# A change to a kernel

A Trainium2 kernel in Tile for eight cores. Each change is traced through the code before it is run; then its result is given, and at the end why.

## The inputs

From the reference program:

~~~python
kernel_name = 'mk_xattn_ffn_d1_seqx_r2_f5041a'
~~~

The reference program's inputs, by name, type and shape, before any split over the cores:

~~~text
x: bfloat16 [64, 512, 512]
ctx_1024: bfloat16 [64, 77, 512]
L0_xattn_Wq: bfloat16 [512, 16, 32]
L0_xattn_Wk: bfloat16 [512, 4, 32]
L0_xattn_Wv: bfloat16 [512, 4, 32]
L0_xattn_Wo: bfloat16 [32, 512]
L0_ffn_weight: bfloat16 [512, 512]
L0_ffn_bias: bfloat16 [512]
~~~

## The kernel

This version passes the check below.

~~~python
import numpy as np
import ml_dtypes
from contextlib import ExitStack
from concourse import mybir, bass
from concourse.libnrt import get_dma_mask_from_physical, PhysicalAddress, logical_to_physical_core_id
F = mybir.ActivationFunctionType
A = mybir.AluOpType
AX = mybir.AxisListType
E = mybir.EngineType
bf = mybir.dt.bfloat16
f16 = mybir.dt.float16
f32 = mybir.dt.float32
NB = 8
NSLOT = 5
NTOK = 77
OFF = 1536.0
CRED = 2
NPIECE = [4, 4, 4, 2, 1]
RD_LO, RD_HI = 1e-18, 1e18
LN127 = float(np.log(127.0))
def input_shard_spec():
    return {
        "x": (("core_a", "core_b", "hbm"), None, None),
        "ctx_1024": (("core_a", "core_b", "hbm"), None, None),
    }
def _tables():
    d = 32
    inv = 1.0 / 10000.0 ** (np.arange(0, d, 2, dtype=np.float32) / d)
    def tab(pos):
        ang = pos[None, :].astype(np.float32) * inv[:, None].astype(np.float32)
        ang = np.repeat(ang, 2, axis=0)
        ang = np.tile(ang, (4, 1))
        return np.cos(ang).astype(np.float32), np.sin(ang).astype(np.float32)
    pos = np.array([4 * p + j for j in range(4) for p in range(128)])
    cq, sq = tab(pos)
    ck, sk = tab(np.arange(NTOK))
    return np.concatenate([cq, sq], 1), np.concatenate([ck, sk], 1)
def kernel(tc, ins, outs):
    nc = tc.nc
    out = outs[0]
    x, ctx = ins["x"], ins["ctx_1024"]
    Wq, Wk, Wv, Wo = (ins["L0_xattn_" + n] for n in ("Wq", "Wk", "Wv", "Wo"))
    Wf, bias_in = ins["L0_ffn_weight"], ins["L0_ffn_bias"]
    V, S_, T, G, SY = nc.vector, nc.scalar, nc.tensor, nc.gpsimd, nc.sync
    tq, tk = _tables()
    d_tq = nc.inline_tensor(tq.astype(ml_dtypes.bfloat16), name="d_tq")
    d_tk = nc.inline_tensor(tk, name="d_tk")
    d_idb = nc.inline_tensor(np.eye(128, dtype=ml_dtypes.bfloat16), name="d_idb")
    d_id = nc.inline_tensor(np.eye(128, dtype=np.float32), name="d_id")
    inv_sqrt = 1.0 / np.sqrt(32.0)
    nc.scalar.preload_act_table_set("natural_log_exp_and_others")
    with ExitStack() as es:
        cp = es.enter_context(tc.sbuf_pool(name="c", bufs=1))
        pp = es.enter_context(tc.psum_pool(name="ps", bufs=1))
        p1s = es.enter_context(ExitStack())
        p1 = p1s.enter_context(tc.sbuf_pool(name="p1", bufs=1))
        wp = p1s.enter_context(tc.sbuf_pool(name="w", bufs=2))
        def aux(shape, dt=f32):
            return pp.tile(shape, dt, tag="fill", name="aux", bufs=1)
        def ps(shape, dt=f32, tag="ps"):
            return pp.tile(shape, dt, tag=tag, name="ps", bufs=2)
        xts = {}
        def load_x(b):
            t = wp.tile([128, 4, 512], bf, name="xin", bufs=9)
            SY.dma_start(out=t[:], in_=x[b].rearrange("(p j) e -> p j e", j=4))
            xts[b] = t
        idb = cp.tile([128, 128], bf, name="idb")
        SY.dma_start(out=idb[:], in_=d_idb[:, :])
        load_x(0)
        ctxs = p1.tile([128, 5, 512], bf, name="ctxs")
        cf = ctx.rearrange("b a e -> (b a) e")
        SY.dma_start(out=ctxs[:, 0:3, :], in_=cf[0:384].rearrange("(t p) e -> p t e", p=128))
        wk = p1.tile([128, 4, 4, 32], bf, name="wk")
        SY.dma_start(out=wk[:], in_=Wk.rearrange("(c p) h d -> p c h d", p=128))
        wq = p1.tile([128, 4, 4, 4, 32], bf, name="wq")
        SY.dma_start(out=wq[:].rearrange("p c k g d -> p c (k g d)"),
                     in_=Wq.rearrange("(c p) h d -> p c (h d)", p=128))
        tabk = p1.tile([128, 2, NTOK], f32, name="tabk")
        SY.dma_start(out=tabk[:].rearrange("p a n -> p (a n)"), in_=d_tk[:, :])
        tabb = p1.tile([128, 2, 512], bf, name="tabb")
        SY.dma_start(out=tabb[:].rearrange("p a n -> p (a n)"), in_=d_tq[:, :])
        load_x(1)
        wv = p1.tile([128, 4, 128], bf, name="wv")
        SY.dma_start(out=wv[:], in_=Wv.rearrange("(c p) h d -> p c (h d)", p=128))
        wo = p1.tile([128, 512], bf, name="wo")
        for h in range(4):
            SY.dma_start(out=wo[32 * h:32 * h + 32, :], in_=Wo[:, :])
        load_x(2)
        SY.dma_start(out=ctxs[:, 3, :], in_=cf[384:512])
        SY.dma_start(out=ctxs[0:104, 4, :], in_=cf[512:616])
        for b in range(3, NB):
            load_x(b)
        wfl = wp.tile([128, 4, 512], bf, tag="xin", name="wf", bufs=9)
        SY.dma_start(out=wfl[:], in_=Wf.rearrange("(c p) k -> p c k", p=128))
        idf = cp.tile([128, 128], f32, name="idf")
        SY.dma_start(out=idf[:], in_=d_id[:, :])
        lrow = cp.tile([97, 128], bf, name="lrow")
        rrow = cp.tile([97, 512], bf, name="rrow")
        G.memset(lrow[:], 0.0)
        G.memset(rrow[:], 0.0)
        G.memset(lrow[0:1, :], OFF)
        G.memset(lrow[32:33, :], OFF)
        SY.dma_start(out=rrow[64:65, :], in_=bias_in.rearrange("(o n) -> o n", o=1))
        eps = cp.tile([128, 1], f32, name="eps")
        offt = cp.tile([128, 1], f32, name="offt")
        zero = cp.tile([128, 1], f32, name="zero")
        V.memset(zero[:], 0.0)
        idh = cp.tile([128, 128], f16, name="idh")
        G.tensor_copy(idh[:], idf[:])
        ones = cp.tile([128, 128], f32, name="ones")
        G.memset(ones[:], 1.0)
        v1 = p1.tile([NTOK, NB, 4, 33], bf, name="v1")
        G.memset(v1[:, :, :, 32:33], 1.0)
        wkp = p1.tile([128, 4, 4, 16, 2], bf, name="wkp")
        wkv = wk[:].rearrange("p c h (i t) -> p (c h i) t", t=2)
        wkpv = wkp[:].rearrange("p c h i t -> p (c h i) t")
        wqa = p1.tile([128, 4, 4, 32], f32, name="wqa")
        wqb = p1.tile([128, 4, 4, 32], f32, name="wqb")
        wqs = p1.tile([128, 4, 128], bf, name="wqs")
        xhall = cp.tile([128, NB, 4, 512], bf, name="xh")
        xh = [xhall[:, b] for b in range(NB)]
        mv = cp.tile([128, NB, 4, 2], f32, name="mv")
        lnv = cp.tile([128, NB, 4], f32, name="lnv")
        rstd = cp.tile([128, NB, 4], f32, name="rstd")
        negm = p1.tile([128, NB, 4], f32, name="negm")
        def bn(b, j):
            st = wp.tile([128, 6], f32, name="st", bufs=8)
            V.bn_stats(st[:], xts[b][:, j, :])
            V.bn_aggr(mv[:, b, j, :], st[:])
        def rstd_(b, part=False):
            with tc.high_priority(offset=300):
                rstd__(b, part)
        def rstd__(b, part):
            S_.activation(lnv[:, b, :], mv[:, b, :, 1], F.Ln, bias=eps[:])
            S_.activation(rstd[:, b, :], lnv[:, b, :], F.Exp, scale=-0.5)
            n = 2 if part else 4
            V.tensor_scalar(negm[:, b, 0:n], mv[:, b, 0:n, 0], -1.0, None, A.mult)
        nmrs = cp.tile([128, NB, 4], f32, name="nmrs")
        def nmr_(b):
            V.tensor_tensor(nmrs[:, b, :], negm[:, b, :], rstd[:, b, :], A.mult)
        s12 = cp.tile([128, NB, 2, 4], f32, name="s12")
        def act_mean(b, js):
            for j in js:
                jk = wp.tile([128, 512], bf, name="jk", bufs=2)
                S_.activation(jk[:], xts[b][:, j, :], F.Identity, accum_out=s12[:, b, 0, j:j + 1])
            sl = slice(js[0], js[-1] + 1)
            V.tensor_scalar(mv[:, b, sl, 0], s12[:, b, 0, sl], 1.0 / 512, None, A.mult)
            V.tensor_scalar(negm[:, b, sl], s12[:, b, 0, sl], -1.0 / 512, None, A.mult)
        def act_var(b, js):
            for j in js:
                jk = wp.tile([128, 512], bf, name="jk", bufs=2)
                S_.activation(jk[:], xts[b][:, j, :], F.Square, bias=negm[:, b, j:j + 1], accum_out=s12[:, b, 1, j:j + 1])
            sl = slice(js[0], js[-1] + 1)
            V.tensor_scalar(mv[:, b, sl, 1], s12[:, b, 1, sl], 1.0 / 512, None, A.mult)
        def xhat(b, j, eng):
            if eng is S_:
                S_.activation(xh[b][:, j, :], xts[b][:, j, :], F.Identity, bias=nmrs[:, b, j:j + 1], scale=rstd[:, b, j:j + 1])
                return
            eng.tensor_scalar(xh[b][:, j, :], xts[b][:, j, :], negm[:, b, j:j + 1], rstd[:, b, j:j + 1], A.add, A.mult)
        ctxT = [p1.tile([128, 4, 384], bf, name="ctxT0"), p1.tile([128, 4, 308], bf, name="ctxT1")]
        kcall = p1.tile([128, 2, 308], bf, name="kc")
        kc = [kcall[:, hf, :] for hf in range(2)]
        ksall = p1.tile([128, 2, 308], bf, name="ks")
        ks = [ksall[:, hf, :] for hf in range(2)]
        ck = tabk[:, 0:1, :].broadcast_to([128, 4, NTOK])
        sk = tabk[:, 1:2, :].broadcast_to([128, 4, NTOK])
        wkpf = wkp[:].rearrange("p c h i t -> p c (h i t)")
        wkf = wk[:].rearrange("p c h d -> p c (h d)")
        def ctx_T(hf, cs_):
            for c in cs_:
                if hf == 0:
                    pt = ps([128, 384], bf)
                    for t in range(3):
                        T.transpose(pt[:, 128 * t:128 * t + 128], ctxs[:, t, 128 * c:128 * c + 128], idb[:])
                    S_.copy(ctxT[0][:, c, :], pt[:])
                else:
                    pt = aux([128, 2, 128], bf)
                    T.transpose(pt[:, 0, :], ctxs[:, 3, 128 * c:128 * c + 128], idb[:])
                    T.transpose(pt[:, 1, 0:104], ctxs[0:104, 4, 128 * c:128 * c + 128], idb[0:104, 0:104])
                    G.tensor_copy(ctxT[1][:, c, 0:76], ctxT[0][:, c, 308:384])
                    V.tensor_copy(ctxT[1][:, c, 76:308], pt[:].rearrange("p u t -> p (u t)")[:, 0:232])
        kts = {}
        def kproj_mm(hf, u):
            if u == 0:
                t1 = wp.tile([128, 4, 4, NTOK], bf, name="kt", bufs=1)
                kts[hf] = t1
            w_ = (wkf, wkpf)[u]
            kp = aux([128, 4, NTOK])
            for c in range(4):
                T.matmul(kp[:].rearrange("p b a -> p (b a)"), w_[:, c, :], ctxT[hf][:, c, 0:308], start=c == 0, stop=c == 3)
            kts[hf, u] = kp
        def kproj_rope(hf, u):
            kp, t1 = kts[hf, u], kts[hf]
            if hf == 1:
                kb = wp.tile([128, 4, NTOK], bf, name="kb", bufs=2)
                S_.copy(kb[:], kp[:])
                G.tensor_tensor(t1[:, 2 * u], kb[:], ck, A.mult)
                G.tensor_tensor(t1[:, 2 * u + 1], kb[:], sk, A.mult)
                if u == 1:
                    G.tensor_tensor(kc[hf].rearrange("p (b a) -> p b a", b=4), t1[:, 0], t1[:, 3], A.add)
                    G.tensor_tensor(ks[hf].rearrange("p (b a) -> p b a", b=4), t1[:, 1], t1[:, 2], A.subtract)
                return
            V.tensor_tensor(t1[:, 2 * u], kp[:], ck, A.mult)
            V.tensor_tensor(t1[:, 2 * u + 1], kp[:], sk, A.mult)
            if u == 1:
                V.tensor_tensor(kc[hf].rearrange("p (b a) -> p b a", b=4), t1[:, 0], t1[:, 3], A.add)
                V.tensor_tensor(ks[hf].rearrange("p (b a) -> p b a", b=4), t1[:, 1], t1[:, 2], A.subtract)
        def vproj(hf):
            vp = aux([NTOK, 4, 128])
            for bb in range(4):
                for c in range(4):
                    T.matmul(vp[:, bb, :], ctxT[hf][:, c, NTOK * bb:NTOK * bb + NTOK], wv[:, c, :], start=c == 0, stop=c == 3)
            S_.copy(v1[:, 4 * hf:4 * hf + 4, :, 0:32], vp[:].rearrange("p b (h d) -> p b h d", h=4))
        wbar4 = cp.tile([128, 1], bf, name="wbar4")
        woc = cp.tile([128, 512], bf, name="woc")
        def out_proj():
            wosum = p1.tile([128, 1], f32, name="wosum")
            wbar = p1.tile([128, 1], f32, name="wbar")
            S_.activation(woc[:], wo[:], F.Identity, accum_out=wosum[:])
            V.tensor_scalar(wbar[:], wosum[:], -0.25 / 512, None, A.mult)
            V.tensor_scalar(wbar4[:], wosum[:], 0.25 / 512, None, A.mult)
            S_.activation(woc[:], wo[:], F.Identity, bias=wbar[:], scale=0.25)
        oTall = cp.tile([128, NB, 512], bf, name="oT")
        oT = [oTall[:, b] for b in range(NB)]
        ymax = cp.tile([128, NB * 4], f32, name="ymax")
        ssq = cp.tile([128, NB * 4], f32, name="ssq")
        mu = cp.tile([128, NB, 4], f32, name="mu")
        def ymm(b, j, tag="y"):
            yp = pp.tile([128, 512], f32, tag=tag, name="yp", bufs=2)
            T.matmul(yp[:], idb[:], xh[b][:, j, :], start=True, stop=False)
            T.matmul(yp[:], oT[b][:, 128 * j:128 * j + 128], woc[:], start=False, stop=True)
            return yp
        st_ = {"wf": wfl}
        def filler(src, n):
            fill = aux([128, 256])
            with tc.high_priority(offset=-100000):
                for _ in range(n):
                    T.matmul(fill[:], idb[:], src, start=True, stop=True)
        def x_T(b, jj):
            if jj == 0:
                xT = wp.tile([128, 4, 4, 128], bf, name="xT", bufs=3)
                st_["xT", b] = xT
            pt = ps([128, 2, 4, 128], bf)
            for u in range(2):
                for c in range(4):
                    T.transpose(pt[:, u, c, :], xh[b][:, 2 * jj + u, 128 * c:128 * c + 128], idb[:])
            st_["xTp", b, jj] = pt
        def x_ev(b, jj, eng):
            pt, xT = st_["xTp", b, jj], st_["xT", b]
            dst = xT[:, :, 2 * jj:2 * jj + 2, :].rearrange("p c u t -> p u c t")
            if eng is S_:
                S_.copy(dst, pt[:])
            else:
                V.tensor_copy(dst, pt[:])
        def q_mm(b):
            xT = st_["xT", b]
            qp = ps([128, 512])
            for c in range(4):
                T.matmul(qp[:], wqs[:, c, :], xT[:, c].rearrange("p j t -> p (j t)"), start=c == 0, stop=c == 3)
            st_["qp", b] = qp
        def q_ev(b):
            qb = wp.tile([128, 512], bf, name="qb")
            S_.copy(qb[:], st_["qp", b][:])
            st_["qb", b] = qb
        def rope(b, eng):
            src = st_["qb", b] if ("qb", b) in st_ else st_["qp", b]
            qc = wp.tile([128, 512], bf, name="qc", bufs=3)
            qs = wp.tile([128, 512], bf, name="qs", bufs=3)
            eng.tensor_tensor(qc[:], src[:], tabb[:, 0, :], A.mult)
            eng.tensor_tensor(qs[:], src[:], tabb[:, 1, :], A.mult)
            st_["q", b] = (qc, qs)
        def score(b, hh):
            if hh == 0:
                P = wp.tile([NTOK, 4, 512], bf, name="P", bufs=3)
                st_["P", b] = P
            P = st_["P", b]
            qc, qs = st_["q", b]
            ksl = slice(NTOK * (b % 4), NTOK * (b % 4) + NTOK)
            sps = {}
            for h in hh, hh + 1:
                sp = sps[h] = pp.tile([NTOK, 512], f32, tag="s", name="sp", bufs=2)
                T.matmul(sp[:], kc[b // 4][32 * h:32 * h + 32, ksl], qc[32 * h:32 * h + 32, :], start=True, stop=False)
            for h in hh, hh + 1:
                T.matmul(sps[h][:], ks[b // 4][32 * h:32 * h + 32, ksl], qs[32 * h:32 * h + 32, :], start=False, stop=True)
            st_["sps", b, hh] = sps
        def expo(b, h):
            S_.activation(st_["P", b][:, h, :], st_["sps", b, h // 2 * 2][h][:], F.Exp, scale=inv_sqrt)
        def attv(b, k, tag="av", bufs=1):
            P = st_["P", b]
            if k == 0:
                ot = wp.tile([128, 4, 128], bf, name="ot")
                st_["ot", b] = ot
            ot = st_["ot", b]
            av = pp.tile([128, 8, 33], f32, tag=tag, name="av", bufs=bufs)
            for j in range(2):
                for h in range(4):
                    T.matmul(av[:, 4 * j + h, :], P[:, h, 256 * k + 128 * j:256 * k + 128 * j + 128], v1[:, b, h, :], start=True, stop=True)
            st_["av", b, k] = av
        rdall = p1.tile([128, NB, 4, 4], f32, name="rdall")
        def norm(b, k):
            for _ in norm_steps(b, k):
                pass
        def o_T(b):
            op = ps([128, 512], bf)
            for j in range(4):
                T.transpose(op[:, 128 * j:128 * j + 128], st_["ot", b][:, j, :], idb[:])
            st_["op", b] = op
        def oT_ev(b):
            V.tensor_copy(oT[b], st_["op", b][:])
        def ystat(b, j, tag="y"):
            if j == 0:
                y2 = wp.tile([128, 4, 512], bf, name="y2", bufs=3)
                st_["y2", b] = y2
            st_["yp", b, j] = ymm(b, j, tag)
        def ysq(b, j):
            S_.activation(st_["y2", b][:, j, :], st_["yp", b, j][:], F.Square, accum_out=ssq[:, 4 * b + j:4 * b + j + 1])
        def ytree(b, part=2):
            y2 = st_["y2", b]
            for n in (256, 128, 64, 32)[:1] if part == 0 else (128, 64, 32) if part == 1 else (256, 128, 64, 32):
                V.tensor_tensor(y2[:, :, 0:n], y2[:, :, 0:n], y2[:, :, n:2 * n], A.max)
            if part > 0:
                V.tensor_reduce(ymax[:, 4 * b:4 * b + 4], y2[:, :, 0:32], AX.X, A.max)
        def norm_steps(b, k):
            av, ot = st_["av", b, k], st_["ot", b]
            rd = rdall[:, b, 2 * k:2 * k + 2, :]
            V.reciprocal(rd.rearrange("p u h -> p (u h)"), av[:, :, 32])
            yield
            rd2 = wp.tile([128, 2, 4], f32, name="rd2")
            V.tensor_tensor(rd2[:], rd, rstd[:, b, 2 * k:2 * k + 2].unsqueeze(2).broadcast_to([128, 2, 4]), A.mult)
            yield
            V.tensor_tensor(ot[:, 2 * k:2 * k + 2, :].rearrange("p u (h d) -> p (u h) d", h=4), av[:, :, 0:32],
                            rd2[:].rearrange("p u h -> p (u h)").unsqueeze(2).broadcast_to([128, 8, 32]), A.mult)
            yield
        def omean(b):
            mp = aux([128, 4])
            for j in range(4):
                T.matmul(mp[:, j:j + 1], oT[b][:, 128 * j:128 * j + 128], wbar4[:], start=True, stop=True)
            S_.copy(mu[:, b, :], mp[:])
        chk = p1.tile([128, NB, 16], f32, name="chk")
        ok = p1.tile([128, 2], f32, name="ok")
        def guard(b0, b1, k):
            r = rdall[:, b0:b1].rearrange("p b u h -> p b (u h)")
            V.tensor_scalar(chk[:, b0:b1], r, RD_LO, None, A.is_ge)
            V.scalar_tensor_tensor(chk[:, b0:b1], r, RD_HI, chk[:, b0:b1], A.is_le, A.mult)
            V.tensor_reduce(ok[:, k:k + 1], chk[:, b0:b1], AX.XY, A.min)
        def guard_flag():
            ok1 = p1.tile([128, 1], f32, name="ok1")
            V.tensor_tensor(ok1[:], ok[:, 0:1], ok[:, 1:2], A.mult)
            fp_ = aux([1, 128])
            T.transpose(fp_[:], ok1[:], idf[:])
            flag = p1.tile([1, 1], mybir.dt.int32, name="flag")
            V.tensor_reduce(flag[:], fp_[:], AX.X, A.min)
            return flag
        def exact():
            with tc.For_i(0, NB) as b:
                xs = wp.tile([128, 1, 4, 512], bf, tag="xT", name="xs", bufs=3)
                V.tensor_copy(xs[:], xhall[:, bass.ds(b, 1)])
                kx = wp.tile([128, 2, 1, NTOK], bf, name="kx", bufs=1)
                for u, kk in enumerate((kcall, ksall)):
                    V.tensor_copy(kx[:, u], kk[:].rearrange("p h (b a) -> p (h b) a", a=NTOK)[:, bass.ds(b, 1), :])
                vx = wp.tile([NTOK, 1, 4, 33], bf, name="vx", bufs=1)
                V.tensor_copy(vx[:], v1[:, bass.ds(b, 1)])
                rx = wp.tile([128, 1, 4], f32, name="rx", bufs=1)
                V.tensor_copy(rx[:], rstd[:, bass.ds(b, 1), :])
                xT = wp.tile([128, 4, 4, 128], bf, tag="xT", name="xTe", bufs=3)
                for j in range(4):
                    pt = ps([128, 4, 128], bf)
                    for c in range(4):
                        T.transpose(pt[:, c, :], xs[:, 0, j, 128 * c:128 * c + 128], idb[:])
                    V.tensor_copy(xT[:, :, j, :], pt[:])
                qp = ps([128, 512])
                for c in range(4):
                    T.matmul(qp[:], wqs[:, c, :], xT[:, c].rearrange("p j t -> p (j t)"), start=c == 0, stop=c == 3)
                qb = wp.tile([128, 512], bf, tag="qb", name="qbe", bufs=2)
                S_.copy(qb[:], qp[:])
                qr = wp.tile([128, 2, 512], bf, name="qre", bufs=1)
                for u in 0, 1:
                    V.tensor_tensor(qr[:, u, :], qb[:], tabb[:, u, :], A.mult)
                P = wp.tile([NTOK, 4, 512], bf, tag="P", name="Pe", bufs=3)
                ot = wp.tile([128, 4, 128], bf, tag="ot", name="ote", bufs=2)
                for j in range(4):
                    jt = slice(128 * j, 128 * j + 128)
                    pe = wp.tile([128, 4, NTOK], bf, name="pe", bufs=1)
                    for h in range(4):
                        hs_ = slice(32 * h, 32 * h + 32)
                        sp = pp.tile([128, NTOK], f32, tag="s", name="se", bufs=2)
                        for u in 0, 1:
                            T.matmul(sp[:], qr[hs_, u, jt], kx[hs_, u, 0, :], start=u == 0, stop=u == 1)
                        rm = wp.tile([128, 1], f32, name="rm")
                        V.tensor_reduce(rm[:], sp[:], AX.X, A.max)
                        df = wp.tile([128, NTOK], f32, name="df")
                        V.tensor_scalar(df[:], sp[:], rm[:], None, A.subtract)
                        S_.activation(pe[:, h, :], df[:], F.Exp, scale=inv_sqrt)
                    pt = ps([NTOK, 4, 128], bf)
                    for h in range(4):
                        T.transpose(pt[:, h, :], pe[:, h, :], idb[:])
                    V.tensor_copy(P[:, :, jt], pt[:])
                    av = pp.tile([128, 4, 33], f32, tag="av", name="ave", bufs=1)
                    for h in range(4):
                        T.matmul(av[:, h, :], P[:, h, jt], vx[:, 0, h, :], start=True, stop=True)
                    rd = wp.tile([128, 4], f32, name="rde")
                    V.reciprocal(rd[:], av[:, :, 32])
                    V.tensor_scalar(rd[:], rd[:], rx[:, 0, j:j + 1], None, A.mult)
                    V.tensor_tensor(ot[:, j, :].rearrange("p (h d) -> p h d", h=4), av[:, :, 0:32],
                                    rd[:].unsqueeze(2).broadcast_to([128, 4, 32]), A.mult)
                op = ps([128, 512], bf)
                for j in range(4):
                    T.transpose(op[:, 128 * j:128 * j + 128], ot[:, j, :], idb[:])
                os_ = wp.tile([128, 1, 512], bf, name="ose", bufs=1)
                V.tensor_copy(os_[:, 0, :], op[:])
                V.tensor_copy(oTall[:, bass.ds(b, 1), :], os_[:])
                sy = wp.tile([128, 3, 1, 4], f32, name="sye", bufs=1)
                y2 = wp.tile([128, 512], bf, tag="jk", name="y2e", bufs=2)
                mp = aux([128, 4])
                for j in range(4):
                    yp = pp.tile([128, 512], f32, tag="y", name="ype", bufs=2)
                    T.matmul(yp[:], idb[:], xs[:, 0, j, :], start=True, stop=False)
                    T.matmul(yp[:], os_[:, 0, 128 * j:128 * j + 128], woc[:], start=False, stop=True)
                    S_.activation(y2[:], yp[:], F.Square, accum_out=sy[:, 1, 0, j:j + 1])
                    V.tensor_reduce(sy[:, 0, 0, j:j + 1], y2[:], AX.X, A.max)
                    T.matmul(mp[:, j:j + 1], os_[:, 0, 128 * j:128 * j + 128], wbar4[:], start=True, stop=True)
                V.tensor_copy(sy[:, 2, 0, :], mp[:])
                V.tensor_copy(ymax[:, bass.ds(b * 4, 4)], sy[:, 0, 0, :])
                V.tensor_copy(ssq[:, bass.ds(b * 4, 4)], sy[:, 1, 0, :])
                V.tensor_copy(mu[:, bass.ds(b, 1), :], sy[:, 2])
        wt = cp.tile([128, 4, 512], bf, name="wt")
        ws = cp.tile([128, 1], f32, name="ws")
        rws = cp.tile([128, 1], f32, name="rws")
        wff = {}
        def ffn_a():
            wab = p1.tile([128, 512], bf, name="wab")
            acc = p1.tile([128, 4], f32, name="acc")
            wff["acc"] = acc
            for k in range(4):
                S_.activation(wab[:], st_["wf"][:, k, :], F.Abs, accum_out=acc[:, k:k + 1])
        def ffn_b():
            acc1 = p1.tile([128, 1], f32, name="acc1")
            V.tensor_reduce(acc1[:], wff["acc"][:], AX.X, A.add)
            sp = aux([128, 1])
            T.matmul(sp[:], ones[:], acc1[:], start=True, stop=True)
            V.tensor_scalar(ws[:], sp[:], 1.0 / 262144, None, A.mult)
            V.reciprocal(rws[:], ws[:])
            thr = p1.tile([128, 2], f32, name="thr")
            V.tensor_scalar(thr[:, 0:1], ws[:], 0.5, None, A.mult)
            V.tensor_scalar(thr[:, 1:2], ws[:], -0.5, None, A.mult)
            wff["thr"] = thr
            wff["ta"] = p1.tile([128, 4, 512], bf, name="ta")
            wff["tb"] = p1.tile([128, 4, 512], bf, name="tb")
        def ffn_c(k):
            ta, tb, thr = wff["ta"], wff["tb"], wff["thr"]
            (V if k > 0 else G).tensor_scalar(ta[:, k, :], st_["wf"][:, k, :], thr[:, 0:1], None, A.is_gt)
            (V if k > 0 else G).tensor_scalar(tb[:, k, :], st_["wf"][:, k, :], thr[:, 1:2], None, A.is_lt)
            (V if k > 0 else G).tensor_tensor(ta[:, k, :], ta[:, k, :], tb[:, k, :], A.subtract)
        def ffn_d(kc_):
            pt = aux([128, 512], bf)
            for oc in range(4):
                T.transpose(pt[:, 128 * oc:128 * oc + 128], wff["ta"][:, oc, 128 * kc_:128 * kc_ + 128], idb[:])
            if kc_ % 2:
                S_.copy(wt[:, kc_, :], pt[:])
            else:
                V.tensor_copy(wt[:, kc_, :], pt[:])
        def ffn_e():
            onesb = p1.tile([128, 1], bf, name="onesb")
            G.memset(onesb[:], 1.0)
            sp2 = aux([1, 512])
            for kc_ in range(4):
                T.matmul(sp2[:], onesb[:], wt[:, kc_, :], start=kc_ == 0, stop=kc_ == 3)
            S_.mul(rrow[0:1, :], sp2[:], -1.0)
            V.scalar_tensor_tensor(rrow[32:33, :], sp2[:], -1.0, rrow[0:1, :], A.mult, A.subtract)
        zt = p1.tile([128, 256], bf, name="zt")
        V.memset(zt[:], 0.0)
        ms = es.enter_context(ExitStack())
        ms.enter_context(tc.manual_schedule(engines={E.PE, E.Activation, E.DVE, E.Pool}))
        def filler(n):
            fill = aux([128, 256])
            for _ in range(n):
                T.matmul(fill[:], zt[:, 0:128], zt[:], start=True, stop=True)
        V.memset(eps[:], 1e-5)
        V.memset(offt[:], OFF)
        G.tensor_scalar(wkpv[:, :, 0:1], wkv[:, :, 1:2], -1.0, 0.0, A.mult, A.add)
        G.tensor_copy(wkpv[:, :, 1:2], wkv[:, :, 0:1])
        G.tensor_tensor(wqa[:], wq[:, :, :, 0, :], wq[:, :, :, 1, :], A.add)
        def yfill(n, src=None):
            fl = pp.tile([128, 256], f32, tag="y", name="fl", bufs=2)
            with tc.high_priority(offset=-150):
                for _ in range(n):
                    T.matmul(fl[:], zt[:, 0:128], zt[:] if src is None else src, start=True, stop=True)
        def reload(b):
            pass
        def run(*fs):
            for f in fs:
                if f is not None:
                    f()
        def nsteps(b, k):
            g_ = norm_steps(b, k) if 0 <= b < NB else None
            return [(lambda: next(g_)) if g_ is not None else None] * 3
        G.tensor_tensor(wqb[:], wq[:, :, :, 2, :], wq[:, :, :, 3, :], A.add)
        filler(14)
        for j in range(4):
            bn(0, j)
        ctx_T(0, [0, 1])
        rstd_(0)
        nmr_(0)
        ctx_T(0, [2, 3])
        xhat(0, 0, V)
        xhat(0, 1, V)
        xhat(0, 2, S_)
        xhat(0, 3, S_)
        reload(0)
        kproj_mm(0, 0)
        x_T(0, 0)
        x_ev(0, 0, S_)
        kproj_rope(0, 0)
        bn(1, 0)
        x_T(0, 1)
        x_ev(0, 1, V)
        V.tensor_tensor(wqs[:].rearrange("p c (h d) -> p c h d", h=4), wqa[:], wqb[:], A.add)
        kproj_mm(0, 1)
        act_mean(1, [2, 3])
        q_mm(0)
        kproj_rope(0, 1)
        act_var(1, [2, 3])
        q_ev(0)
        rope(0, V)
        vproj(0)
        ms.close()
        yfill(8)
        bn(1, 1)
        rstd_(1, True)
        nmr_(1)
        for j in range(4):
            xhat(1, j, (G, G, S_, S_)[j])
        reload(1)
        for i in range(NB):
            hs, hv, hy, ht = i < NB, 0 <= i - 1 < NB, 0 <= i - 2 < NB, i - 3 >= 0
            hx, hb = i + 2 < NB, i + 3 < NB
            if i > 0 and i + 1 < NB:
                q_ev(i + 1)
            if hs:
                score(i, 0)
            if i == 1:
                kproj_mm(1, 0)
                kproj_rope(1, 0)
                kproj_mm(1, 1)
                kproj_rope(1, 1)
            if ht:
                ytree(i - 3, 0)
            if hs:
                expo(i, 0)
                expo(i, 1)
            if i == 0:
                for k in 0, 1:
                    x_T(1, k)
                    x_ev(1, k, (S_, V)[k])
                q_mm(1)
                q_ev(1)
                rope(1, V)
                out_proj()
                for j in range(4):
                    bn(2, j)
                rstd_(2)
                nmr_(2)
            if i + 2 < NB:
                for j in range(4):
                    xhat(i + 2, j, S_ if i == 0 and j >= 2 else G)
                reload(i + 2)
            if i > 0 and i + 1 < NB:
                rope(i + 1, V)
            n0, n1 = nsteps(i - 1, 0), nsteps(i - 1, 1)
            if hv:
                attv(i - 1, 0)
            run(n0[0])
            if hb:
                bn(i + 3, 0)
            run(n0[1])
            if hb:
                bn(i + 3, 1)
            run(n0[2])
            if ht:
                ytree(i - 3, 1)
            if hy:
                ystat(i - 2, 0)
                ysq(i - 2, 0)
            if hs:
                score(i, 2)
                expo(i, 2)
                expo(i, 3)
            if hy:
                ystat(i - 2, 1)
                ysq(i - 2, 1)
            if hx:
                x_T(i + 2, 0)
                x_ev(i + 2, 0, S_)
            if hv:
                attv(i - 1, 1)
            run(n1[0])
            if hb:
                bn(i + 3, 2)
            run(n1[1])
            if hb:
                bn(i + 3, 3)
                rstd_(i + 3)
            run(n1[2])
            if hy:
                ystat(i - 2, 2)
                ysq(i - 2, 2)
            if hx:
                x_T(i + 2, 1)
                x_ev(i + 2, 1, V)
            if hy:
                ystat(i - 2, 3)
                ysq(i - 2, 3)
            if hv:
                o_T(i - 1)
                oT_ev(i - 1)
            if hx:
                q_mm(i + 2)
            if hv:
                omean(i - 1)
            if i < 2:
                yfill(14)
            if i == 0:
                ctx_T(1, [0, 1, 2, 3])
            if i == 2:
                vproj(1)
            if i == 2:
                ffn_a()
                ffn_b()
                ffn_c(0)
            if i == 3:
                ffn_c(1)
            if i == 4:
                ffn_c(2)
                ffn_c(3)
            if i == 5:
                for k in range(4):
                    ffn_d(k)
                ffn_e()
        L = NB - 1
        with tc.high_priority():
            attv(L, 0)
            attv(L, 1, "ps", 2)
            norm(L, 0)
            norm(L, 1)
            o_T(L)
            oT_ev(L)
        for j in range(4):
            ystat(L - 1, j)
            ysq(L - 1, j)
        ytree(L - 2)
        for j in range(4):
            ystat(L, j, ("y", "s")[j % 2])
            ysq(L, j)
            V.tensor_reduce(ymax[:, 4 * L + j:4 * L + j + 1], st_["yp", L, j][:], AX.X, A.max, apply_absolute_value=True)
        guard(0, L, 0)
        guard(L, NB, 1)
        flag = guard_flag()
        ytree(L - 1)
        V.tensor_tensor(ymax[:, 4 * L:], ymax[:, 4 * L:], ymax[:, 4 * L:], A.mult)
        omean(L)
        every = cp.tile([1, 8, 1], f32, name="every")
        var2 = cp.tile([128, 32], f32, name="var2")
        std = cp.tile([128, NB, 4], f32, name="std")
        stdf = std[:].rearrange("p b j -> p (b j)")
        rstdf = rstd[:].rearrange("p b j -> p (b j)")
        rs2 = cp.tile([128, 32], f32, name="rs2")
        mu1 = cp.tile([128, 32], f32, name="mu1")
        rv2 = cp.tile([128, 32], f32, name="rv2")
        am = cp.tile([128, 32], f32, name="am")
        am1 = cp.tile([128, 1], f32, name="am1")
        mine = cp.tile([1, 1], f32, name="mine")
        lnv2 = cp.tile([128, 32], f32, name="lnv2")
        S_.activation(std[:], lnv[:], F.Exp, scale=0.5)
        V.tensor_tensor(rs2[:], rstdf, rstdf, A.mult)
        V.tensor_scalar(rs2[:], rs2[:], 1e-5, None, A.mult)
        def chain():
            V.scalar_tensor_tensor(var2[:], ssq[:], 1.0 / 512, rs2[:], A.mult, A.add)
            V.reciprocal(rv2[:], var2[:])
            V.tensor_tensor(am[:], ymax[:], rv2[:], A.mult)
            V.tensor_reduce(am1[:], am[:], AX.X, A.max)
            tp = ps([1, 128])
            T.transpose(tp[:], am1[:], idf[:])
            V.tensor_reduce(mine[:], tp[:], AX.X, A.max)
            V.tensor_tensor(mu1[:], mu[:].rearrange("p b j -> p (b j)"), stdf, A.mult)
            V.tensor_tensor(mu1[:], mu1[:], mv[:, :, :, 0].rearrange("p b j -> p (b j)"), A.add)
            S_.activation(lnv2[:], var2[:], F.Ln)
        chain()
        safe = nc.values_load(flag[0:1, 0:1], min_val=0, max_val=1)
        with tc.If(safe == 0):
            exact()
            chain()
        def p2r(t):
            b, j = t // 4, t % 4
            yp = ymm(b, j)
            r = cp.tile([128, 512], bf, name="r", bufs=4)
            S_.activation(r[:], yp[:], F.Identity, bias=mu1[:, t:t + 1], scale=stdf[:, t:t + 1])
            st_["p2", t] = [yp, r]
        def p2q(t):
            q16 = cp.tile([128, 512], f16, name="q16", bufs=3)
            S_.activation(q16[:], st_["p2", t][0][:], F.Identity, bias=offt[:], scale=g[:, t:t + 1])
            st_["p2", t][0] = q16
        m_all = cp.tile([1, 1], f32, name="m_all")
        for t in range(2):
            p2r(t)
        p1s.close()
        p2 = es.enter_context(tc.sbuf_pool(name="p2", bufs=1, reuse_waits="tile"))
        land = [[p2.tile([128, 7, 2048 // n], bf, name=f"land{s}_{j}") for j in range(n)] for s, n in enumerate(NPIECE)]
        with tc.collective(replica_groups=[list(range(8))], shared_outs=[every[:]], sems=1) as cc:
            cc.remote_dma_broadcast_einops(every[:], mine[:], remote_sem=cc.sems[0], repeat="R p f -> S p R f")
            cc.wait_inc(cc.sems[0], 16, acquire=[every[:]])
        with tc.collective(replica_groups=[list(range(8))], shared_outs=[l[:] for s in land for l in s],
                           sems=sum(NPIECE) + 2 * (NB - NSLOT)) as cc:
            V.tensor_reduce(m_all[:], every[:].rearrange("p r f -> p (r f)"), AX.X, A.max)
            mb = ps([128, 1])
            T.matmul(mb[:], ones[0:1, :], m_all[:], start=True, stop=True)
            lnm = cp.tile([128, 1], f32, name="lnm")
            S_.activation(lnm[:], mb[:], F.Ln)
            hb = cp.tile([128, 1], f32, name="hb")
            V.tensor_scalar(hb[:], lnm[:], -0.5, LN127, A.mult, A.add)
            g = cp.tile([128, 32], f32, name="g")
            S_.activation(g[:], lnv2[:], F.Exp, bias=hb[:], scale=-0.5)
            isc = cp.tile([128, 2], f32, name="isc")
            S_.activation(isc[:, 0:1], hb[:], F.Exp, scale=-1.0)
            S_.activation(isc[:, 1:2], hb[:], F.Exp)
            cs = cp.tile([128, 1], f32, name="cs")
            V.tensor_tensor(cs[:], isc[:, 0:1], ws[:], A.mult)
            V.scalar_tensor_tensor(lrow[64:65, :], ones[64:65, :], isc[64:65, 1:2], rws[64:65, 0:1].broadcast_to([1, 128]), A.mult, A.mult)
            def p2b(t):
                q16, r = st_["p2", t]
                qp = ps([128, 4, 128], f16)
                for c in range(4):
                    T.transpose(qp[:, c, :], q16[:, 128 * c:128 * c + 128], idh[:])
                qT = cp.tile([128, 4, 128], f16, name="qT", bufs=3)
                V.tensor_scalar(qT[:], qp[:], OFF + 127, OFF - 128, A.min, A.max)
                st_["qT", t] = qT
            def p2c(t):
                b, j = t // 4, t % 4
                qT = st_["qT", t]
                fp = pp.tile([128, 512], f32, tag="s", name="fp", bufs=2)
                for c in range(4):
                    T.matmul(fp[:], qT[:, c, :], wt[:, c, :], start=c == 0, stop=False)
                T.matmul(fp[:], lrow[:], rrow[:], start=False, stop=True)
                V.scalar_tensor_tensor(stg[b][:, j, :], fp[:], cs[:], st_["p2", t][1][:], A.mult, A.add)
            stg = xh
            NT = 4 * NB
            for t in range(NT + 2):
                if 2 <= t < NT:
                    p2r(t)
                if t < NT:
                    p2q(t)
                if 0 <= t - 1 < NT:
                    p2b(t - 1)
                if 0 <= t - 2 < NT:
                    p2c(t - 2)
            ov = out.rearrange("b (p j) e -> b p (j e)", j=4)
            oj = out.rearrange("(r b) (p j) e -> p r b j e", b=NB, j=4)
            sems = list(cc.sems)
            arr = [[sems.pop(0) for _ in range(n)] for n in NPIECE] + [[sems.pop(0)] for _ in range(NB - NSLOT)]
            credit = sems
            with tc.manual_schedule(engines={E.Pool, E.SP}):
                for arm in tc.SwitchCoreId([E.Pool, E.SP], n=256):
                    rank = arm.logical % 8
                    base = arm.logical - rank
                    root = logical_to_physical_core_id(base, int(arm) // 128, trn_type="TRN2")
                    if rank != 0:
                        pa = PhysicalAddress.from_phys(root)
                        mask = get_dma_mask_from_physical(arm.pa.phys, root)
                        for b in range(NB):
                            if b >= NSLOT:
                                cc.wait_inc(credit[b - NSLOT], CRED, block_collective=True)
                            pieces = land[b % NSLOT]
                            w = 2048 // len(pieces)
                            for k, ld in enumerate(pieces):
                                src = stg[b].rearrange("p j e -> p (j e)")[:, k * w:k * w + w]
                                cc.remote_dma(ld[:, rank - 1, :], src, remote_sem=arr[b][k if b < NSLOT else 0],
                                              pid=pa.pnc, routing_id=pa.rid, dma_engine_mask=mask)
                    else:
                        tot = 0
                        for r_ in range(1, 8):
                            ph = logical_to_physical_core_id(base + r_, int(arm) // 128, trn_type="TRN2")
                            tot += bin(get_dma_mask_from_physical(ph, root)).count("1")
                        cc.wait_entry_barrier(synchronizes=[])
                        for b in range(NB):
                            pieces = land[b % NSLOT]
                            n = len(pieces)
                            w = 4 // n
                            if b >= NSLOT:
                                SY.dma_start(out=ov[b], in_=stg[b].rearrange("p j e -> p (j e)"))
                                cc.wait_inc(arr[b][0], tot * n, acquire=[l[:] for l in pieces])
                            for k in range(n):
                                if b < NSLOT:
                                    SY.dma_start(out=ov[b][:, k * w * 512:(k + 1) * w * 512],
                                                 in_=stg[b][:, k * w:(k + 1) * w, :].rearrange("p j e -> p (j e)"))
                                    cc.wait_inc(arr[b][k], tot, acquire=[pieces[k][:]])
                                if n == 4:
                                    SY.dma_start(out=oj[:, 1:8, b, k, :], in_=pieces[k][:])
                                else:
                                    for r_ in range(1, 8):
                                        SY.dma_start(out=ov[8 * r_ + b][:, k * w * 512:(k + 1) * w * 512], in_=pieces[k][:, r_ - 1, :])
                            if b + NSLOT < NB:
                                up = cc.remote_sem_update_broadcast(credit[b], release=[l[:] for l in pieces])
                                assert up is None or up.ins.remote_sem_inc() == 8 * CRED
                        for k in range(NB - NSLOT):
                            cc.wait_inc(credit[k], CRED, block_collective=True)
~~~

## The check

Each version is built for the chip and then run in the instruction-level simulator with its race detector on. The run must end, and the outputs must be finite and agree with the reference within bounds. A version can fail by a data race, a semaphore race, a deadlock, NaN or inf, wrong values, a read of memory that it has not written, or a refusal by the build. The simulator fills memory that was never written with NaN and refuses most reads of bytes that still belong to an earlier tile. Tile gives a tile its slot at its first write; tiles of one tag take their slots in the order in which the code first writes them, while other ready work may be reordered; a deadlock over slots is found when the kernel is built. The race detector takes semaphore waits and drains, with what follows from them, as order. Queue order serves between TensorE's matmuls and transposes, except in the row-tile case below; on another engine it does not order a compute instruction's write after an earlier compute instruction's read, whatever the distance. It also counts as data races, when nothing orders them, two engines on one PSUM bank and 32-partition quadrant, reads included; two matmuls from different row tiles of one tiling mode into one bank and quadrant; and two Pool instructions in which different Q7 cores both read or both write the same 16 partitions, the cores being counted from each operand's start partition. A wait on an engine's compute instruction covers its earlier compute instructions. Most reads of SBUF or PSUM bytes last written under another tensor's name are refused, padding included.

## Change 1, to the kernel above

~~~diff
--- before.py
+++ after.py
@@ -60,13 +60,16 @@
         def ps(shape, dt=f32, tag="ps"):
             return pp.tile(shape, dt, tag=tag, name="ps", bufs=2)
         xts = {}
-        def load_x(b):
+        def load_x(b, n=1):
             t = wp.tile([128, 4, 512], bf, name="xin", bufs=9)
-            SY.dma_start(out=t[:], in_=x[b].rearrange("(p j) e -> p j e", j=4))
+            xv = x[b].rearrange("(p j) e -> p j e", j=4)
+            for k in range(n):
+                sl = slice(4 // n * k, 4 // n * (k + 1))
+                SY.dma_start(out=t[:, sl, :], in_=xv[:, sl, :])
             xts[b] = t
         idb = cp.tile([128, 128], bf, name="idb")
+        load_x(0, 4)
         SY.dma_start(out=idb[:], in_=d_idb[:, :])
-        load_x(0)
         ctxs = p1.tile([128, 5, 512], bf, name="ctxs")
         cf = ctx.rearrange("b a e -> (b a) e")
         SY.dma_start(out=ctxs[:, 0:3, :], in_=cf[0:384].rearrange("(t p) e -> p t e", p=128))
@@ -77,9 +80,9 @@
                      in_=Wq.rearrange("(c p) h d -> p c (h d)", p=128))
         tabk = p1.tile([128, 2, NTOK], f32, name="tabk")
         SY.dma_start(out=tabk[:].rearrange("p a n -> p (a n)"), in_=d_tk[:, :])
+        load_x(1)
         tabb = p1.tile([128, 2, 512], bf, name="tabb")
         SY.dma_start(out=tabb[:].rearrange("p a n -> p (a n)"), in_=d_tq[:, :])
-        load_x(1)
         wv = p1.tile([128, 4, 128], bf, name="wv")
         SY.dma_start(out=wv[:], in_=Wv.rearrange("(c p) h d -> p c (h d)", p=128))
         wo = p1.tile([128, 512], bf, name="wo")
@@ -225,8 +228,9 @@
         ymax = cp.tile([128, NB * 4], f32, name="ymax")
         ssq = cp.tile([128, NB * 4], f32, name="ssq")
         mu = cp.tile([128, NB, 4], f32, name="mu")
-        def ymm(b, j, tag="y"):
-            yp = pp.tile([128, 512], f32, tag=tag, name="yp", bufs=2)
+        def ymm(b, j, tag="y", bufs=2, yp=None):
+            if yp is None:
+                yp = pp.tile([128, 512], f32, tag=tag, name="yp", bufs=bufs)
             T.matmul(yp[:], idb[:], xh[b][:, j, :], start=True, stop=False)
             T.matmul(yp[:], oT[b][:, 128 * j:128 * j + 128], woc[:], start=False, stop=True)
             return yp
@@ -411,9 +415,9 @@
                 V.tensor_copy(oTall[:, bass.ds(b, 1), :], os_[:])
                 sy = wp.tile([128, 3, 1, 4], f32, name="sye", bufs=1)
                 y2 = wp.tile([128, 512], bf, tag="jk", name="y2e", bufs=2)
-                mp = aux([128, 4])
+                mp = ps([128, 4])
                 for j in range(4):
-                    yp = pp.tile([128, 512], f32, tag="y", name="ype", bufs=2)
+                    yp = pp.tile([128, 512], f32, tag="s", name="ype", bufs=2)
                     T.matmul(yp[:], idb[:], xs[:, 0, j, :], start=True, stop=False)
                     T.matmul(yp[:], os_[:, 0, 128 * j:128 * j + 128], woc[:], start=False, stop=True)
                     S_.activation(y2[:], yp[:], F.Square, accum_out=sy[:, 1, 0, j:j + 1])
@@ -511,17 +515,17 @@
         x_T(0, 0)
         x_ev(0, 0, S_)
         kproj_rope(0, 0)
-        bn(1, 0)
+        V.tensor_tensor(wqs[:].rearrange("p c (h d) -> p c h d", h=4), wqa[:], wqb[:], A.add)
         x_T(0, 1)
         x_ev(0, 1, V)
-        V.tensor_tensor(wqs[:].rearrange("p c (h d) -> p c h d", h=4), wqa[:], wqb[:], A.add)
         kproj_mm(0, 1)
-        act_mean(1, [2, 3])
         q_mm(0)
         kproj_rope(0, 1)
+        act_mean(1, [2, 3])
+        q_ev(0)
         act_var(1, [2, 3])
-        q_ev(0)
         rope(0, V)
+        bn(1, 0)
         vproj(0)
         ms.close()
         yfill(8)
@@ -673,6 +677,26 @@
         S_.activation(std[:], lnv[:], F.Exp, scale=0.5)
         V.tensor_tensor(rs2[:], rstdf, rstdf, A.mult)
         V.tensor_scalar(rs2[:], rs2[:], 1e-5, None, A.mult)
+        def p2y(t, yp=None, tag="y", bufs=2):
+            st_["p2", t] = [ymm(t // 4, t % 4, tag, bufs, yp), None]
+        def p2r(t, r=None):
+            if r is None:
+                r = cp.tile([128, 512], bf, name="r", bufs=4)
+            S_.activation(r[:], st_["p2", t][0][:], F.Identity, bias=mu1[:, t:t + 1], scale=stdf[:, t:t + 1])
+            st_["p2", t][1] = r
+        def mean():
+            V.tensor_tensor(mu1[:], mu[:].rearrange("p b j -> p (b j)"), stdf, A.mult)
+            V.tensor_tensor(mu1[:], mu1[:], mv[:, :, :, 0].rearrange("p b j -> p (b j)"), A.add)
+        fill2 = pp.tile([128, 256], f32, tag="fill", name="fill2", bufs=1)
+        def warm(n):
+            for _ in range(n):
+                T.matmul(fill2[:], idb[:], xh[0].rearrange("p j e -> p (j e)")[:, 0:256], start=True, stop=True)
+        mean()
+        p2y(0)
+        p2r(0)
+        p2y(1)
+        p2r(1)
+        warm(6)
         def chain():
             V.scalar_tensor_tensor(var2[:], ssq[:], 1.0 / 512, rs2[:], A.mult, A.add)
             V.reciprocal(rv2[:], var2[:])
@@ -681,27 +705,22 @@
             tp = ps([1, 128])
             T.transpose(tp[:], am1[:], idf[:])
             V.tensor_reduce(mine[:], tp[:], AX.X, A.max)
-            V.tensor_tensor(mu1[:], mu[:].rearrange("p b j -> p (b j)"), stdf, A.mult)
-            V.tensor_tensor(mu1[:], mu1[:], mv[:, :, :, 0].rearrange("p b j -> p (b j)"), A.add)
             S_.activation(lnv2[:], var2[:], F.Ln)
         chain()
         safe = nc.values_load(flag[0:1, 0:1], min_val=0, max_val=1)
         with tc.If(safe == 0):
             exact()
+            mean()
+            for t in range(2):
+                yp, r = st_["p2", t]
+                p2y(t, yp)
+                p2r(t, r)
             chain()
-        def p2r(t):
-            b, j = t // 4, t % 4
-            yp = ymm(b, j)
-            r = cp.tile([128, 512], bf, name="r", bufs=4)
-            S_.activation(r[:], yp[:], F.Identity, bias=mu1[:, t:t + 1], scale=stdf[:, t:t + 1])
-            st_["p2", t] = [yp, r]
         def p2q(t):
             q16 = cp.tile([128, 512], f16, name="q16", bufs=3)
             S_.activation(q16[:], st_["p2", t][0][:], F.Identity, bias=offt[:], scale=g[:, t:t + 1])
             st_["p2", t][0] = q16
         m_all = cp.tile([1, 1], f32, name="m_all")
-        for t in range(2):
-            p2r(t)
         p1s.close()
         p2 = es.enter_context(tc.sbuf_pool(name="p2", bufs=1, reuse_waits="tile"))
         land = [[p2.tile([128, 7, 2048 // n], bf, name=f"land{s}_{j}") for j in range(n)] for s, n in enumerate(NPIECE)]
@@ -710,9 +729,12 @@
             cc.wait_inc(cc.sems[0], 16, acquire=[every[:]])
         with tc.collective(replica_groups=[list(range(8))], shared_outs=[l[:] for s in land for l in s],
                            sems=sum(NPIECE) + 2 * (NB - NSLOT)) as cc:
+            p2y(2, tag="av", bufs=1)
+            warm(8)
             V.tensor_reduce(m_all[:], every[:].rearrange("p r f -> p (r f)"), AX.X, A.max)
             mb = ps([128, 1])
             T.matmul(mb[:], ones[0:1, :], m_all[:], start=True, stop=True)
+            warm(8)
             lnm = cp.tile([128, 1], f32, name="lnm")
             S_.activation(lnm[:], mb[:], F.Ln)
             hb = cp.tile([128, 1], f32, name="hb")
@@ -744,6 +766,8 @@
             stg = xh
             NT = 4 * NB
             for t in range(NT + 2):
+                if 2 < t < NT:
+                    p2y(t)
                 if 2 <= t < NT:
                     p2r(t)
                 if t < NT:
~~~

### Trace

1. Hunks in the diff's order.
 - `load_x(b, n=1)`: one or four DMAs into one `xin` tile. `load_x(0, 4)` moves ahead of `idb`, and `load_x(1)` ahead of `tabb`.
 - `ymm`: new arguments `bufs` and `yp`; an existing PSUM tile may be passed in.
 - `exact()`: `mp` moves from tag `fill` to `ps`, and `ype` from tag `y` to `s`.
 - Start-up under `manual_schedule`: the `wqs` add moves earlier, `act_mean` and `bn(1, 0)` later, and `q_ev(0)` before `act_var`.
 - New `p2y`, split `p2r`, `mean`, `fill2` (tag `fill`, one slot) and `warm`. Tokens 0 and 1 are computed before `chain()`.
 - `chain` loses the `mu1` lines. The If body gains `mean()` and a redo of tokens 0 and 1. The old `p2r` block goes.
 - In the second collective: `p2y(2, tag="av", bufs=1)`, `warm(8)` twice, and `p2y(t)` for t > 2 in the loop.

2. Loads. With n=1, `sl` is 0:4, the old transfer. With n=4, it is 0:1, 1:2, 2:3, 3:4, and source and destination share the slice. All 2048 elements per partition of x[0] are written. `bn(0, j)` reads `xts[0][:, j, :]`, and Tile places the wait on the piece. Nine `xin` slots hold x0..x7 and `wfl`, so no load waits on a release. Order on the queue is not relied on; each reader waits for its own data.

3. Start-up: could the new fixed order form a cycle?
 - PE: kproj_mm(0,0), x_T(0,0), x_T(0,1), kproj_mm(0,1), q_mm(0), vproj(0).
 - DVE: xhat 0 and 1, rope(0,0), wqs, x_ev(0,1), kproj_rope(0,1), the mean scalars, the variance scalar, rope(0), bn(1,0).
 - ACT: xhat 2 and 3, x_ev(0,0), the means, q_ev(0), the squares, vproj's copy.

 Tag `fill` has one slot: kproj_mm(0,1) waits for DVE's rope(0,0), which needs only kproj_mm(0,0). `wqs` waits on Pool's `wqa` and `wqb`, which wait only on the `wq` load. q_mm(0) takes the third `ps` slot after x_T(0,0), freed by ACT's x_ev(0,0), and it needs x_ev(0,1) and `wqs`, both earlier on DVE. kproj_rope(0,1) needs kproj_mm(0,1), which precedes q_mm on PE.

4. The same order, ACT against DVE. `act_var` uses `bias=negm[:, b, j:j + 1]`, written by DVE after kproj_rope(0,1). ACT has q_ev(0) in front of it, which waits for q_mm(0) on PE. DVE's mean scalars wait for ACT's means, and these precede q_ev. DVE's variance scalar waits for the squares, which do not wait on anything later on DVE. rope(0, V) then reads `qb`. vproj(0) takes `fill` after kproj_rope(0,1) has read it. Every edge points to earlier work in these lists, so no cycle appears.

5. Are the statistics of x1 complete? `rstd_(1, True)` reads mv[:,1,:,1]. Rows 0 and 1 come from bn(1,0) and bn(1,1), rows 2 and 3 from `act_var`. `negm` 0:2 is written by `rstd__`, 2:4 by `act_mean`. All writes precede the reads in program order.

6. PSUM banks: `fill` 1, `ps` 2, `y` 2, `s` 2, `av` 1, which is eight of eight. `yp` under `av` is 512 fp32 = 2048 bytes, one bank; the older `av` tile of 8·33·4 = 1056 bytes is padded to a bank. No new tag is added.

7. `fill2` holds the only `fill` slot from `warm(6)` to the last `warm(8)`. Does any `aux` tile first written after it need that slot? `guard_flag`'s `fp_` and omean(L)'s `mp` are written earlier in code and read by DVE and ACT, so they free. In between lie `chain` (`ps`), `exact` and `mb` (`ps`). The one `aux` in `exact` was `mp`, now `ps([128, 4])`. The `ffn_*`, `vproj` and `kproj` calls all lie earlier. No starving request remains.

8. Tag `y`: tokens 0 and 1 hold both slots from before `chain()` until `p2q(0)` and `p2q(1)`. `exact` would have needed `y` inside the If, but `ype` is now on `s`, whose earlier users (`se`, read by DVE) release. The j loop has four `ype`, each read by ACT, over two slots. `mp` holds one `ps` slot through that loop and `op` was released by `V.tensor_copy(os_...)`, so this is enough. p2y(0) itself follows ystat(L, 0) and ystat(L, 2), both freed by ysq and the reduce.

9. Different row tiles: `se` uses 32-row matmuls, `ype` a full-array matmul on the same slots. A slot passes on only after DVE has read `se` or ACT has read `ype`, so a wait separates the writes. The four column results in `mp` are single matmuls with start=True. The Trainium skill's page on PSUM says such a flag clears bits and not data, so finished columns survive.

10. Redo in the If. `yp, r = st_["p2", t]` gets both tiles, since p2r filled index 1. `p2y(t, yp)` rewrites the bank after ACT's earlier read, with start=True then accumulation, and `p2r(t, r)` rewrites `r`. `mean()` precedes it and reads the new `mu`. Is anything stale on the safe path? `mu1` comes from the first `mean()`, after omean(L) and `std` have been written; `chain` no longer needs it. `ymax` and `ssq` feed only `chain`, repeated last. Both branches leave consistent values.

11. Main loop, by hand.
 - t=0: p2q(0) reads token 0's bank.
 - t=1: p2q(1), p2b(0).
 - t=2: no p2y, since `2 < t`; p2r(2) reads the `av` bank filled earlier; p2q(2), p2b(1), p2c(0).
 - t=3: p2y(3) takes the `y` slot of token 0, whose last reader p2q(0) is already emitted.
 - t=16: the slot of token 14 is free after p2q(14).
 - t=31: the slot of token 29 is free after p2q(29).
 - t=32 and 33 only drain.

 The tiles `r` have four slots: r4 follows r0, read by p2c(0) at t=2. `q16` replaces index 0 and p2c reads index 1 as before.

12. The `av` slot: the last earlier users are attv(L, 0), read by norm, and `ave` inside the If, read by DVE. p2y(2) follows both in code. No later `av` tile is requested.

13. `stg = xh`: could p2c overwrite what p2y or `warm` still reads? p2c(t) writes xh[b][:, j, :] two trips after p2y(t). `warm` reads the first 256 columns of xh[0], row 0, and its last call is before p2c(0). Tile orders the DVE write after these PE reads. xh[0] is fully written by the xhat calls, so there is no NaN input.

14. Legality and lifetimes: the operands of p2y and `warm` (`idb`, `xhall`, `oTall`, `woc`) are in `cp`, not the closed `p1`. They are bf16 SBUF into fp32 PSUM, N = 512 or 256. ACT and DVE read PSUM only as before, and SBUF gains no tag: `r` has the same four slots. `g` is defined before p2q is called. Names are bound before use: `mu1`, `std`, `stdf` precede `mean()`.

15. Two engines on one bank: `fill2` is written by PE only and sits alone in its bank; `mb` and `tp` sit in `ps`. The TensorE write of p2y(t) and the ACT reads of one `yp` are joined by tile dependencies.

16. Weighing. No fault is met. The riskiest new accesses are the long-held `fill2` and the two `y` slots across the If; they are closed by `mp = ps([128, 4])` and `tag="s", name="ype"`. The fixed start-up order closes without a cycle. The forecast is that the check is passed.

Verdict before the run: it passes the check (chance of passing: 88 in 100).

### Result

The version passed the check.

## Why change 1 passed

A near version deadlocked:

~~~text
concourse.bass_interp.DeadlockException: Deadlock detected!
Tile ave_1650 (needed by I-1553, BassTileLoopBlock from kernel.py::359) is waiting for a slot of tag 'av' of pool 'ps' (bufs=1); all of that tag's slots are held by yp_1521.
If the tiles on a line above must be live at the same time, raise bufs= for their tag or give some of them another tag.
Core 0 deadlocked waiting for tile slot ave_1650 (space=PSUM, bytes=262144, tag=Some("av_ps_99")) in instruction I-1553
Core 0, ins I-1842, InstTensorTensor from kernel.py::688 deadlocked waiting for instruction I-1841, InstTensorCopy from kernel.py::429 to complete in instruction I-1842
[cut]
~~~

From that version to this one:

~~~diff
--- before.py
+++ after.py
@@ -416,7 +416,7 @@
                 sy = wp.tile([128, 3, 1, 4], f32, name="sye", bufs=1)
                 y2 = wp.tile([128, 512], bf, tag="jk", name="y2e", bufs=2)
-                mp = aux([128, 4])
+                mp = ps([128, 4])
                 for j in range(4):
-                    yp = pp.tile([128, 512], f32, tag="y", name="ype", bufs=2)
+                    yp = pp.tile([128, 512], f32, tag="s", name="ype", bufs=2)
                     T.matmul(yp[:], idb[:], xs[:, 0, j, :], start=True, stop=False)
                     T.matmul(yp[:], os_[:, 0, 128 * j:128 * j + 128], woc[:], start=False, stop=True)
@@ -697,5 +697,4 @@
         p2y(1)
         p2r(1)
-        p2y(2, tag="av", bufs=1)
         warm(6)
         def chain():
@@ -713,9 +712,8 @@
             exact()
             mean()
-            for t in range(3):
+            for t in range(2):
                 yp, r = st_["p2", t]
                 p2y(t, yp)
-                if r is not None:
-                    p2r(t, r)
+                p2r(t, r)
             chain()
         def p2q(t):
@@ -732,4 +730,5 @@
         with tc.collective(replica_groups=[list(range(8))], shared_outs=[l[:] for s in land for l in s],
                            sems=sum(NPIECE) + 2 * (NB - NSLOT)) as cc:
+            p2y(2, tag="av", bufs=1)
             warm(8)
             V.tensor_reduce(m_all[:], every[:].rearrange("p r f -> p (r f)"), AX.X, A.max)
~~~

The easiest break is a PSUM slot taken before `tc.If(safe == 0)` and released only after it, while `exact()` needs that tag. Tag `av` has `bufs=1`, and `exact()` asks for it with `tag="av", name="ave", bufs=1`. The near version wrote `p2y(2, tag="av", bufs=1)` before `chain()`; that tile is read by `p2r(2)` and `p2q(2)` in the later loop, so its slot could not return before the branch. The message says this: `ave_1650` waits for tag `av`, "all of that tag's slots are held by yp_1521". Here the call stands in the second collective, after `exact()`, so `ave` gets the slot first; the If loop is accordingly `range(2)`.

The same rule, from the code and the message, covers two more tags. `yp` of units 0 and 1 holds both `y` slots until `p2q`, and `fill2` holds the single `fill` slot until the last `warm(8)`. In `exact()`, `ype` now uses tag `s`, and `mp` uses `ps`, whose tiles are released there. The near version still had `ype` on `y` and `mp = aux(...)`; those would likely have blocked too, but no message about them is printed. In the kernel before the change, `p2r` came after the If and `fill2` did not exist.

On a chip. No chip run of this version is shown, and a pass in the simulator leaves that open.

The trace in hindsight. Steps 7, 8 and 12 decided it: `fill2`, the two `y` slots and the `av` slot. Step 16 left `av` out of its riskiest accesses, though that is the tag the near run blocked on.

Step 3, "takes the third `ps` slot": `ps` has two slots (`bufs=2`); counted from x_T(0,0) it is the third `ps` tile (the seventh in code order, after four from `ctx_T`), and it reuses the slot of x_T(0,0). Step 3, "which wait only on the `wq` load": under the fixed Pool order the two `wkpv` instructions, which read `wk`, stand ahead of `wqa`. Step 3, "needs only kproj_mm(0,0)": that rope also reads `ck` and `sk` from the loaded `tabk`. None of these makes a cycle.

The pass settles the slots and the start-up order.

To carry over. When work is hoisted above a conditional block and its PSUM tile is read after it, check for each held tag that the block asks for no slot of that tag beyond those left free, even if the block rarely runs.
